# A change to a kernel

A Trainium2 kernel in raw Bass. Each change is traced through the code before it is run; then its result is given, and at the end why.

## The kernel

This version passes the check below. Parts that the changes do not touch are left out, as marked.

~~~python
from contextlib import ExitStack
import concourse.bass as bass
from concourse import mybir
F32 = mybir.dt.float32
F32R = mybir.dt.float32r
BF16 = mybir.dt.bfloat16
U32 = mybir.dt.uint32
ALU = mybir.AluOpType
ACT = mybir.ActivationFunctionType
AX = mybir.AxisListType
ds = bass.ds
P = 128
B, S, D = 16, 256, 128
N = B * S
NT = N // P
TB = S // P
EPS = 1e-5
H0, HD0 = 16, 8
H1, HD1 = 8, 16
E = 8
# ... lines 21 to 26 stand in the diff
NEG = -1e30
GH = 4
G0 = B * H0 // GH
G1 = B * H1 // GH
MIDDLE = 4
GPB0 = H0 // GH
RING = 8
PAIRS = RING // 2
# ... lines 35 to 37 left out
NB = N // BLK
TPB = BLK // P
# ... lines 40 to 43 left out
def build(nc, a, out):
    ctx = ExitStack()
    with ctx:
        def sb(name, shape, dt=F32, where=ctx):
            return where.enter_context(nc.sbuf_tensor(name, shape, dt))
        def sem(name):
            return ctx.enter_context(nc.semaphore(name))
        def dram(name, shape, dt=F32):
            return nc.dram_tensor(name, shape, dt, kind="Internal").ap()
        qk_parts = dram("qk_parts", [B, 2, 3, P, S], BF16)
# ... lines 54 to 62 stand in the diff
        before = sb("before", [P, P], BF16)
        ones_h = sb("ones_h", [P, P], BF16)
        moments = sb("moments", [P, NT, 2])
# ... lines 66 to 77 left out
        rank_e = sb("rank_e", [P, 2, E])
        eps = sb("eps", [P, 1])
        warm = sb("warm", [P, 1])
        rb1_s = sb("rb1_s", [P, H1])
# ... lines 82 to 88 stand in the diff
        w_k = sb("w_k", [P, P], where=era)
# ... lines 90 to 96 stand in the diff
        r_a = sb("r_a", [P, 2, NT, E], where=era)
        r_b = sb("r_b", [P, 2, NT, E], where=era)
        r_s = sb("r_s", [P, 8, 2, NT], where=era)
        rank = sb("rank", [P, NT, E], where=era)
# ... lines 101 to 111 stand in the diff
        wv_tok = sb("wv_tok", [P, 2, TB, D], where=era)
        wvn = sb("wvn", [P, 2, S], where=era)
        rden = sb("rden", [P, 2, TB, GH], where=era)
# ... lines 115 to 119 left out
        with ExitStack() as part:
            tables = sb("tables", [P, 3, P], where=part)
            stats = sb("stats", [P, 4, TB, 6], where=part)
            mom0 = sb("mom0", [P, 4, TB, 2], where=part)
            xn_ring = sb("xn_ring", [P, 4, TB, D], where=part)
# ... lines 125 to 127 left out
        with ExitStack() as part:
            stats1 = sb("stats1", [P, NT, 6], where=part)
            o_ring = sb("o_ring", [P, 2, S], where=part)
            probs = sb("probs", [P, 2, 3, 512], where=part)
        era.close()
        era = ExitStack()
        x_hl = sb("x_hl", [P, 2, N], where=era)
        w1_h = sb("w1_h", [P, E, FH1], where=era)
        w1_l = sb("w1_l", [P, E, FH1], where=era)
        w_raw = sb("w_raw", [P, 2, FH1], where=era)
        w1_first = sb("w1_first", [P, FH1], where=era)
        gT = sb("gT", [P, 2 * P], where=era)
        with ExitStack() as part:
            logits1 = sb("logits1", [P, NT, E], where=part)
            gam = sb("gam", [P, 2, S], where=part)
            v1 = sb("v1", [P, NT, H1, HD1], where=part)
            sg = sb("sg", [P, NT, D], where=part)
# ... lines 145 to 149 left out
            order = sb("order", [P, NT, E, E], where=part)
# ... lines 151 to 175 left out
        ps = ctx.enter_context(nc.psum_tensor("ps", [P, 8, 512], F32))
        x_in = [sem(f"x_in{c}") for c in range(len(ARRIVE) - 1)]
        w_in, late_in, experts_in = sem("w_in"), sem("late_in"), sem("experts_in")
        zeroed = sem("zeroed")
# ... lines 180 to 187 left out
        kept = [sem(f"kept{v}") for v in range(4)]
# ... lines 189 to 203 left out
        out_done = sem("out_done")
        scattered, expert_rows, xgt_mm, xgt_put = (sem(n) for n in ("scattered", "expert_rows", "xgt_mm", "xgt_put"))
# ... lines 206 to 211 stand in the diff
        p1_mm = sem("p1_mm")
        qk1_mm, qk1_scaled, qk1_hi, qk1_res, qk1_mid, qk1_lo = (
# ... lines 214 to 232 left out
        def num(g): return g[0] * RING + g[1]
        def div(g, by): return g[0] * (RING // by) + g[1] // by
        def plus(g, k): return g[0], g[1] + k
        def at(g, size): return g[1] % size
        def known(g): return isinstance(g[0], int)
# ... lines 238 to 252 left out
        def past(g, n):
            return not known(g) or num(g) >= n
# ... lines 255 to 258 left out
        def within(g, total):
            return not known(g) or num(g) < total
        def wait_kept(eng, times):
            for v in range(4):
                eng.wait_ge(kept[v], times * 16 * B // 4)
# ... lines 264 to 292 left out
        EARLY, LATE = slice(0, NT * 3 // 4), slice(NT * 3 // 4, NT)
        TAIL0 = 4
        TAIL1 = 7
        SUMS = 5
        PARTS = 8
        GATES = G1 + 1
        def ps_t(u): return ps[:, 4 * u, 0:S]
        def ps_qk(u): return ps[:, 4 * u + 1, :]
        def ps_v(u): return ps[:, 4 * u + 3, 0:TB * (D + E)].rearrange("p (t c) -> p t c", t=TB)
        def ps_s(c): return ps[:, c, :]
        def ps_st(c): return ps[:, 3 + c, :]
        def ahead_of_all(g): return known(g) and num(g) == 1
        ps_o = ps[:, 6, 0:S]
        ps_tok = ps[:, 6, S:2 * S]
        ps_wv = ps[:, 7, P:P + S]
        ps_m = ps[0:2 * GH, 7, 0:P]
        def ps_count(n): return ps[:, 6 + n, S:2 * S]
        qk_rows = qk_parts.rearrange("b c i (d a h) t -> b c (i d) a (h t)", d=HD0, a=2)
        @block.sync
        def _(sp):
# ... lines 313 to 319 stand in the diff
            def keep_parts(b, v):
                sp.wait_ge(qk_lo, b + 1 + CREDIT)
                sp.dma_start(qk_parts[ds(b, 1)].rearrange("o c i p t -> p (o c i) t"), qk_p[:, v, :, :, :].rearrange("p c i t -> p (c i) t"))\
                  .then_inc(qk_stored[v], 16)
            def load_pair(b, half, r):
                rows = 3 * HD0
                src = qk_rows[ds(b, 1), 1, :, half].rearrange("o r c -> (o r) c")
                sp.dma_start(k_st[0:R0, r, :, :].rearrange("p h t -> p (h t)"), src.unsqueeze(1).broadcast_to([rows, 3, 2 * GH * S]))\
                  .then_inc(stack_in[r], 16)
                src = qk_rows[ds(b, 1), 0, :, half].rearrange("o (i d) c -> (o d) i c", d=HD0)
                for j in range(3):
# ... lines 331 to 337 stand in the diff
            def load_expert(which, e):
                w, name = expert_weights[which]
                sp.dma_start(w[:, ds(e, 1), :, :], a[name][:, ds(e, 1), :, :]).then_inc(experts_in, 16)
            def keep0(b, v):
# ... lines 342 to 348 stand in the diff
            for b in range(4):
                keep0(b, b)
# ... lines 351 to 360 left out
            def move_max(g):
                r = at(g, RING)
                sp.wait_ge(mneg_done, num(g) + 1)
                sp.dma_start(q_st[R0:R0 + 1, r // 2, (r % 2) * GH:(r % 2) * GH + GH, :]
                             .rearrange("o h (t q) -> o (h t) q", t=TB),
                             m_neg[:, r % 4, :]).then_inc(mrow_in[r % 4], 16)
# ... lines 367 to 375 stand in the diff
                    load_pair(div(far, GPB0), at(far, GPB0) // 2, at(far, RING) // 2)
            run_slots(sp, G0, slot, lambda: None, peel=2)
            sp.wait_ge(x1_done, 2)
            sp.dma_start(gam[:, :, :], a["gam"]).then_inc(late_in, 16)
# ... lines 380 to 389 left out
            def keep_x(b, v):
                sp.wait_ge(xl_put, b + 1 + CREDIT)
                sp.dma_start(x_hl[:, :, ds(b * S, S)], xr[:, v, :, :]).then_inc(kept[v], 16)
# ... lines 393 to 398 left out
            def load_queries(b, r, loaded):
                rows = 3 * HD1
# ... lines 401 to 404 left out
            def load_keys(b, r, loaded):
                rows = 3 * HD1
                for first, end, parts in ((0, 2, 3), (2, 3, 2)):
                    src = qk1_rows[ds(b, 1), 1, first * HD1:end * HD1].rearrange("o d c -> (o d) c")
                    n = (end - first) * HD1
                    sp.dma_start(k1_st[first * rows:first * rows + n * parts, ds(r, 1), :, :].rearrange("p o h t -> p (o h t)"),
                                 src.unsqueeze(1).broadcast_to([n, parts, H1 * S])).then_inc(loaded, 16)
# ... lines 412 to 457 left out
            def load_gate(j, e):
                sp.dma_start(gate_b[:, e, :], gate_rows[e:e + 1, ds(j * BLK, BLK)].broadcast_to([P, BLK])).then_inc(gate_in[e], 16)
# ... lines 460 to 482 left out
        def _(pool):
# ... lines 484 to 488 left out
            nc.gpsimd.memset(v_ring[:, :, :, :, :], 1.0).then_inc(zeroed, 1)
            nc.gpsimd.memset(ones_h[:, :], 1.0).then_inc(zeroed, 1)
# ... lines 491 to 502 stand in the diff
            run_sequences(pool, low0)
            def put_values(b, u):
# ... lines 505 to 511 left out
            def scatter(first, end):
                for t in range(first, min(end, NT)):
                    for c in range(2):
# ... lines 515 to 531 stand in the diff
            scatter(0, FIRST)
            for b in range(B - 1):
                if b + 2 < B:
                    pool.wait_ge(pv_done, (b + 1) * GPB0)
# ... lines 536 to 558 stand in the diff
                nc.gpsimd.tensor_tensor(qk1_p[:, v, :, 2, :], qk1_rest[:, u, :, :], qk1_p[:, v, :, 1, :], ALU.subtract).then_inc(qk1_lo, 1)
                pool.wait_ge(sg_put, b + 1)
                nc.gpsimd.tensor_tensor(sg[:, ds(b * TB, TB), :], sg[:, ds(b * TB, TB), :],
                                        gn_b[:, :].unsqueeze(1).broadcast_to([P, TB, D]), ALU.add).then_inc(sg_done, 1)
# ... lines 563 to 575 left out
            def step(b, u, e):
# ... lines 577 to 579 left out
                if more(b, -1) and (not isinstance(b, int) or b >= 1):
                    pool.wait_ge(z_a, b)
                    tiles = z[:, 1 - u % 2, :, :]
                    nc.gpsimd.tensor_tensor(tiles, tiles, gn_w[:, :].unsqueeze(1).broadcast_to([P, TB, D]), ALU.mult).then_inc(z_b, 1)
                    pool.wait_ge(z_b, b)
                    nc.gpsimd.tensor_tensor(tiles, tiles, sg[:, ds((b - 1) * TB, TB), :], ALU.add).then_inc(z_done, 1)
# ... lines 586 to 601 left out
            with pool.Fori(1, 3) as ii:
                for u in range(4):
                    step(ii * 4 + u, u, ii * 2 + u // 2)
                    tiles = ds((ii * 4 + (u - 4)) * (NT // PARTS), NT // PARTS)
                    nc.gpsimd.tensor_tensor(order[:, tiles, :, :], order[:, tiles, :, :],
                                            p1[:, tiles, :].unsqueeze(2).broadcast_to([P, NT // PARTS, E, E]), ALU.mult).then_inc(gates_done, 1)
# ... lines 608 to 611 left out
            def add_expert(j, e):
                pool.wait_ge(yv, j * E + e + 1)
                if e:
                    if e > 1:
                        pool.wait_ge(summed, j * (E - 1) + e - 1)
                    nc.gpsimd.tensor_tensor(acc[:, :], acc[:, :], yt[:, e % 2, :], ALU.add).then_inc(summed, 1)
# ... lines 618 to 627 left out
        def _(act):
            for dst, name in ((ident[:, :], "ident"), (w_q[:, :], "w_q"), (w_k[:, :], "w_k"), (w_vr[:, :], "w_vr"), (rb0[:, :], "rb0")):
                act.dma_start(dst, a[name]).then_inc(w_in, 16)
# ... lines 631 to 661 left out
            def negate_max(g):
                act.wait_ge(mtr_done, num(g) + 1)
                if past(g, 4):
                    act.wait_ge(mrow_in[at(g, 4)], div(g, 4) * 16)
                nc.scalar.activation(m_neg[:, at(g, 4), :], ps_m, ACT.Copy, scale=-1.0).then_inc(mneg_done, 1)
            def evacuate(g):
# ... lines 668 to 670 left out
                nc.scalar.activation(o_ring[:, at(g, 2), :], ps_o, ACT.Copy).then_inc(o_evac, 1)
# ... lines 672 to 680 left out
            def slot(g, late=False):
# ... lines 682 to 693 left out
                if known(g) and num(g) == 1:
                    act.wait_ge(pick_d, 1)
                    nc.scalar.activation(r_s[:, 1, 0, :], r_s[:, 0, 0, :], ACT.Exp).then_inc(pick_e, 1)
            def middle():
                for c in range(SLOTS // 512):
                    act.wait_ge(xgt_mm, c + 1)
                    nc.scalar.activation(xgT[:, c * 512:(c + 1) * 512], ps[:, c, :], ACT.Copy).then_inc(xgt_put, 1)
# ... lines 701 to 709 left out
            def put_down(e):
                act.wait_ge(down_mm, e + 1)
                nc.scalar.activation(y_sb[:, 2 * e:2 * e + 2, :].rearrange("p c d -> p (c d)"), ps[:, 4 + e % 2, 0:2 * D], ACT.Copy)\
                  .then_inc(y_put, 1)
            run_slots(act, G0, slot, middle, peel=2, tail=TAIL0)
            def deviation1(n, tiles):
                act.wait_ge(var_ready, B + n)
                nc.scalar.activation(std[:, tiles], var[:, tiles], ACT.Sqrt).then_inc(std_ready, 1)
# ... lines 718 to 727 left out
            def high_x(b, v):
                act.wait_ge(tr_done, B + b + 1)
                act.wait_ge(p1_mm, b + 1)
                act.wait_ge(kept[v], filled(b, v, 16) + 16 * B // 4)
# ... lines 732 to 762 left out
            def hidden_unit(j, m):
# ... lines 764 to 767 left out
                nc.scalar.activation(r32(f_h[:, m % 4, :]), ps[:, m % 4, :], ACT.Relu).then_inc(f_hi, 1)
            def put_heads(g):
# ... lines 770 to 774 left out
                if past(g, 8):
                    act.wait_ge(z_a, div(g, 2) - 3)
# ... lines 777 to 780 left out
                if past(g, 4):
                    act.wait_ge(ss_done, div(g, 2) - 1)
                nc.scalar.activation(sq[:, u, :, g[1] % 2 * GH * HD1:(g[1] % 2 + 1) * GH * HD1]
                                     .rearrange("p t (h d) -> p t h d", h=GH), heads, ACT.Square).then_inc(ret_put, 1)
            def evacuate1(g):
# ... lines 786 to 788 left out
                nc.scalar.activation(o1_ring[:, at(g, 2), :], ps_o1, ACT.Copy).then_inc(o1_evac, 1)
            act.wait_ge(lg1_put, B + CREDIT)
            def slot(g, late=False):
                u = at(g, 2)
                if known(g) and num(g) == 1:
                    for v in range(3):
                        act.wait_ge(kept[v], 2 * 16 * B // 4)
# ... lines 796 to 819 left out
                if known(g) and num(g) == GATES:
                    act.wait_ge(gt_mm, 1)
                    nc.scalar.activation(gT[:, :], ps_at1, ACT.Copy).then_inc(gt_put, 1)
# ... lines 823 to 842 left out
        def _(dve):
# ... lines 844 to 846 left out
            def variance_of(b, v):
# ... lines 848 to 850 left out
                nc.vector.tensor_scalar(var[:, v * TB:(v + 1) * TB], mom0[:, v, :, 1], EPS, None, ALU.add).then_inc(var_ready, 1)
# ... lines 852 to 854 left out
            def normalise0(b, v):
                dve.wait_ge(rstd_ready, b + 1)
                for t in range(TB):
                    nc.vector.tensor_scalar(xn_ring[:, v, t, :], x[:, ds(b * TB + t, 1), :].rearrange("p o c -> p (o c)"),
                                            mom0[:, v, t, 0:1], rstd[:, v * TB + t:v * TB + t + 1], ALU.subtract, ALU.mult).then_inc(xn_ready, 1)
# ... lines 860 to 864 left out
            def parts0(b, v):
# ... lines 866 to 868 left out
                nc.vector.tensor_tensor(logits0[:, ds(b * TB, TB), :], ps_v(v % 2)[:, :, D:D + E],
                                        rb0[:, :].unsqueeze(1).broadcast_to([P, TB, E]), ALU.add).then_inc(lg_put, 1)
# ... lines 871 to 874 left out
                if more(b, 3):
# ... lines 876 to 878 left out
                    if not isinstance(b, int) or b >= 1:
                        dve.wait_ge(tr_done, b)
                        dve.wait_ge(kept[(v + 3) % 4], filled(b + 3, (v + 3) % 4, 16))
                    normalise0(b + 3, (v + 3) % 4)
# ... lines 883 to 889 stand in the diff
            for first in (0, 2):
                dve.wait_ge(x_in[first // 2], 16)
                for b in (first, first + 1):
# ... lines 893 to 895 left out
                for b in range(first, min(first + 2, 3)):
# ... lines 897 to 902 left out
            def then(instruction):
                step[0] += 1
                instruction.then_inc(routed, 1)
                dve.wait_ge(routed, step[0])
            by_expert = [P, NT, E]
            dve.wait_ge(lg_put, B + CREDIT)
            def mark_best(c):
                left = r_b[:, 0, :, :] if c else logits0[:, :, :]
                if c:
                    then(nc.vector.scalar_tensor_tensor(out=left, in0=picked[:, 0, :, :], scalar=-3e38, in1=logits0[:, :, :],
                                                        op0=ALU.mult, op1=ALU.add))
                best = r_s[:, 2 + c, 0, :]
                then(nc.vector.tensor_reduce(best, left, AX.X, ALU.max))
                then(nc.vector.tensor_tensor(r_a[:, 0, :, :], left, best.unsqueeze(2).broadcast_to(by_expert), ALU.is_equal))
            def pick_first(c):
                then(nc.vector.tensor_tensor(r_a[:, 1, :, :], r_a[:, 0, :, :], rank_e[:, 1, :].unsqueeze(1).broadcast_to(by_expert), ALU.mult))
                then(nc.vector.tensor_reduce(r_s[:, 4, 0, :], r_a[:, 1, :, :], AX.X, ALU.max))
                last = nc.vector.tensor_tensor(picked[:, c, :, :], r_a[:, 1, :, :], r_s[:, 4, 0, :].unsqueeze(2).broadcast_to(by_expert), ALU.is_equal)
                then(last)
                if c:
                    nc.vector.tensor_tensor(chosen[:, :, :], picked[:, 0, :, :], picked[:, 1, :, :], ALU.add).then_inc(counted, 1)
                    nc.vector.tensor_tensor(r_s[:, 0, 0, :], r_s[:, 3, 0, :], r_s[:, 2, 0, :], ALU.subtract).then_inc(pick_d, 1)
            ahead, totals, so_far = r_b[:, 0, :, :], r_a[:, 0, :, :], r_a[:, 1, :, :]
            def take_counts():
                dve.wait_ge(counted, 2)
# ... lines 928 to 934 stand in the diff
                    scan = nc.vector.tensor_tensor_scan(so_far[:, :, e], ones_t[:, :], totals[:, :, e], 0.0, ALU.mult, ALU.add)
                then(scan)
                then(nc.vector.tensor_tensor(r_b[:, 1, :, :], so_far, totals, ALU.subtract))
                then(nc.vector.tensor_tensor(rank[:, :, :], ahead, r_b[:, 1, :, :], ALU.add))
            def pick_places():
                for c in range(2):
                    nc.vector.tensor_tensor(r_a[:, c, :, :], picked[:, c, :, :], rank[:, :, :], ALU.mult)
                    last = nc.vector.tensor_tensor(r_b[:, c, :, :], picked[:, c, :, :], rank_e[:, 0, :].unsqueeze(1).broadcast_to(by_expert), ALU.mult)
                then(last)
            def index_in():
                nc.vector.tensor_reduce(place, r_a[:, :, :, :], AX.X, ALU.add)
# ... lines 946 to 958 stand in the diff
                then(nc.vector.reciprocal(pick_p[:, 0, :], r_s[:, 2, 0, :]))
                then(nc.vector.tensor_tensor(pick_p[:, 1, :], r_s[:, 1, 0, :], pick_p[:, 0, :], ALU.mult))
            def centre_values():
                w_v = w1_raw[:, 2 * P:3 * P].rearrange("p (h d) -> p h d", h=H1)
                then(nc.vector.tensor_reduce(rb1_s[:, 0:H1], w_v, AX.X, ALU.add))
                then(nc.vector.scalar_tensor_tensor(out=w_v, in0=rb1_s[:, 0:H1].unsqueeze(2).broadcast_to([P, H1, HD1]), scalar=-1.0 / HD1,
                                                    in1=w_v, op0=ALU.mult, op1=ALU.add))
            def split_layer1(parts, src):
                hi, lo = parts
                then(nc.vector.tensor_copy(r32(hi[:, :]), src))
# ... lines 969 to 972 left out
            def row_max_first(g):
                dve.wait_ge(s_done, num(g) + 1)
                if past(g, 2):
                    dve.wait_ge(mtr_done, num(g) - 1)
                first = 3 if ahead_of_all(g) else 0
                nc.vector.tensor_reduce(m8[:, at(g, 2), :, 0], ps[:, first, :].rearrange("p (h k) -> p h k", h=GH), AX.X, ALU.max)
            def row_max_second(g):
                first = 3 if ahead_of_all(g) else 0
# ... lines 981 to 988 left out
            def variance_of(tiles):
                dve.wait_ge(x1_done, tiles.stop // (NT // 8))
                for t in range(tiles.start, tiles.stop):
                    nc.vector.bn_aggr(moments[:, t, :], stats1[:, t, :]).then_inc(moments_done, 1)
                dve.wait_ge(moments_done, NT + tiles.stop)
                nc.vector.tensor_scalar(var[:, tiles], moments[:, tiles, 1], EPS, None, ALU.add).then_inc(var_ready, 1)
            def slot(g, late=False):
                if known(g) and num(g) == 1:
                    take_counts()
                if within(plus(g, 3), G0):
                    row_max_first(plus(g, 3))
                if past(g, 2) and within(plus(g, -2), G0):
                    divide(plus(g, -2))
                if within(plus(g, 3), G0):
                    row_max_second(plus(g, 3))
                if known(g) and num(g) == 0:
                    pick_first(1)
                if known(g) and num(g) == 3:
                    count_ahead()
# ... lines 1008 to 1025 stand in the diff
                if k == 0 and past(g, 8):
                    dve.wait_ge(wv_mm, div(g, GPB0) - 1)
                heads = ps_tok.rearrange("p (t h r) -> p t h r", t=TB, h=GH)
                nc.vector.reciprocal(rden[:, at(g, 2), :, :], heads[:, :, :, HD0]).then_inc(inverted, 1)
                dve.wait_ge(inverted, num(g) + 1)
                nc.vector.tensor_tensor(wv_tok[:, u, :, k * GH * HD0:(k + 1) * GH * HD0].rearrange("p t (h d) -> p t h d", h=GH),
                                        heads[:, :, :, 0:HD0], rden[:, at(g, 2), :, :].unsqueeze(3).broadcast_to([P, TB, GH, HD0]), ALU.mult).then_inc(wv_put, 1)
            def add_attention(b):
                dve.wait_ge(wo_mm, b + 1)
                tiles = x[:, ds(b * TB, TB), :]
                nc.vector.tensor_tensor(tiles, tiles, ps_wv.rearrange("p (t c) -> p t c", t=TB), ALU.add).then_inc(x_attn, 1)
# ... lines 1037 to 1054 stand in the diff
                    tile = ds(k * (NT // 8) + v, 1)
# ... lines 1056 to 1061 stand in the diff
                        dve.wait_ge(gated, e)
                    nc.vector.tensor_tensor(act_t[:, :, :].rearrange("p c t -> p (c t)"), ps[:, 2 + e % 2, :],
                                            act_s[:, :, :].rearrange("p c t -> p (c t)"), ALU.mult).then_inc(gate_s, 1)
# ... lines 1065 to 1067 left out
                    nc.vector.tensor_tensor(act_g[:, e % 2, :, :].rearrange("p c t -> p (c t)"), ps[:, e % 2, :],
                                            act_t[:, :, :].rearrange("p c t -> p (c t)"), ALU.mult).then_inc(gated, 1)
# ... lines 1070 to 1075 left out
            run_slots(dve, G0, slot, middle, peel=2, tail=TAIL0)
            def shift_of(n, tiles):
                dve.wait_ge(std_ready, B + n)
                nc.vector.reciprocal(rstd[:, tiles], std[:, tiles]).then_inc(rstd_ready, 1)
                dve.wait_ge(rstd_ready, B + 2 * n - 1)
                nc.vector.scalar_tensor_tensor(out=shift[:, tiles], in0=moments[:, tiles, 0], scalar=-1.0, in1=rstd[:, tiles],
                                               op0=ALU.mult, op1=ALU.mult).then_inc(rstd_ready, 1)
            shift_of(1, EARLY)
            def normalise(b, u):
                t = b * TB
                nc.vector.tensor_scalar(xn1_ring[:, u, 0, :], x[:, ds(t, 1), :].rearrange("p o c -> p (o c)"),
                                        moments[:, ds(t, 1), 0], rstd[:, ds(t, 1)], ALU.subtract, ALU.mult).then_inc(xn_ready, 1)
# ... lines 1088 to 1091 left out
            normalise(0, 0)
            normalise(1, 1)
            dve.wait_ge(tr_done, B + 1)
# ... lines 1095 to 1101 stand in the diff
                nc.vector.tensor_tensor(qk1_rest[:, v % 2, :, :], qk1_s[:, v % 2, :, :], qk1_p[:, v, :, 0, :], ALU.subtract).then_inc(qk1_res, 1)
            def parts(b, v):
                u = v % 2
                dve.wait_ge(qk1_mm, b + 1)
                dve.wait_ge(qk1_res, b + 1)
                nc.vector.tensor_tensor(qk1_s[:, u, :, :], ps_qk1(u).rearrange("p (c t) -> p c t", c=2), gam[:, :, :], ALU.mult).then_inc(qk1_scaled, 1)
# ... lines 1108 to 1111 left out
                nc.vector.tensor_tensor(logits1[:, ds(b * TB, TB), :], p1_both(u)[:, :, 2 * D:PROJ1],
                                        rb1[:, :].unsqueeze(1).broadcast_to([P, TB, E]), ALU.add).then_inc(lg1_put, 1)
# ... lines 1114 to 1132 left out
            def slot(g, late=False):
                u = at(g, 2)
                if known(g) and num(g) == 1:
                    for v in range(2):
                        dve.wait_ge(kept[v], 2 * 16 * B // 4)
                if within(g, G1):
# ... lines 1139 to 1141 left out
                    nc.vector.tensor_tensor(sc[:, u, 0:2, :].rearrange("p c (h t) -> p (c h) t", h=GH),
                                            ps[:, 3 * u:3 * u + 2, :].rearrange("p c (h t) -> p (c h) t", h=GH),
                                            upto[:, :].unsqueeze(1).broadcast_to([P, 2 * GH, P]), ALU.mult).then_inc(masked, 1)
# ... lines 1145 to 1152 left out
                if b is not None:
# ... lines 1154 to 1159 left out
                    nc.vector.tensor_tensor(z[:, v, :, :].rearrange("p t (h d) -> p t h d", h=H1),
                                            ret[:, (g[1] - 5) // 2 % 4, :, :].rearrange("p t (h d) -> p t h d", h=H1),
                                            rs1[:, v, :, :].unsqueeze(3).broadcast_to([P, TB, H1, HD1]), ALU.mult).then_inc(z_a, 1)
                b, v = due(g, 8), half_ring(g, 8)
                if b is not None:
                    dve.wait_ge(at_put, b + 1)
                    tiles = x[:, ds(b * TB, TB), :]
                    nc.vector.tensor_tensor(tiles, tiles, at1_ring[:, v, :, :], ALU.add).then_inc(x_attn, 1)
# ... lines 1168 to 1210 left out
            def sum_before(k):
                tiles = slice(k * NT // SUMS, (k + 1) * NT // SUMS)
                dve.wait_ge(gates_done, 1 + -(-tiles.stop * PARTS // NT))
# ... lines 1214 to 1216 left out
            def keep_experts():
# ... lines 1218 to 1220 left out
                nc.vector.tensor_tensor(gates[:, :, :], up_to, p1[:, :, :], ALU.mult).then_inc(gates_done, 1)
            run_slots(dve, G1, slot, tail=TAIL1)
            def gate_expert(j, e):
# ... lines 1224 to 1232 left out
                nc.vector.scalar_tensor_tensor(out=acc[:, :] if e == 0 else yt[:, e % 2, :], in0=ps[:, 4 + e % 2, :], scalar=b2[:, e:e + 1],
                                               in1=gate_b[:, e, :], op0=ALU.add, op1=ALU.mult).then_inc(yv, 1)
            def finish(j):
                dve.wait_ge(acc_turned, j + 1)
                tiles = x[:, ds(j * TPB, TPB), :]
                nc.vector.tensor_tensor(tiles, tiles, ps[:, 6, :].rearrange("p (t c) -> p t c", t=TPB), ALU.add).then_inc(x2_done, 1)
# ... lines 1239 to 1255 left out
            nc.vector.tensor_tensor(acc[:, :], acc[:, :], yt[:, (E - 1) % 2, :], ALU.add).then_inc(summed, 1)
            finish(NB - 1)
        @block.tensor
        def _(pe):
# ... lines 1260 to 1284 left out
            def scores(g):
                r = at(g, RING)
                qs, ks = (st[:, r // 2, (r % 2) * GH:(r % 2) * GH + GH, :] for st in (q_st, k_st))
                if r % 2 == 0:
                    pe.wait_ge(stack_in[r // 2], div(g, RING) * 64 + 64)
                dst = ps_st if ahead_of_all(g) else ps_s
                if past(g, 2):
                    pe.wait_ge(max_done, 1 if known(g) and num(g) == 2 else num(g))
# ... lines 1293 to 1304 left out
            def turn_max(g):
# ... lines 1306 to 1308 left out
                if g[1] % GPB0 == 1 and past(g, 9):
                    pe.wait_ge(wvn_done, div(plus(g, -9), GPB0) + 1)
                if g[1] % GPB0 == 2 and past(g, 10):
                    pe.wait_ge(x_attn, div(plus(g, -10), GPB0) + 1)
                nc.tensor.transpose(ps_m, m8[:, at(g, 2), :, :].rearrange("p h t -> p (h t)"), ident[:, :]).then_inc(mtr_done, 1)
            def scores_t(g):
# ... lines 1315 to 1325 left out
                pe.wait_ge(mrow_in[r % 4], div(g, 4) * 16 + 16)
# ... lines 1327 to 1333 left out
            def weigh(g):
                k, u = at(g, GPB0), at(g, RING) // GPB0
                pe.wait_ge(exp_done, num(g) + 1)
                if k == 0:
                    pe.wait_ge(v_here, div(g, GPB0) + 1)
# ... lines 1339 to 1387 left out
            def turn_heads(b, u):
                pe.wait_ge(wv_put, b * GPB0 + GPB0)
                if not isinstance(b, int) or b >= 1:
                    pe.wait_ge(x_attn, b)
                for t in range(TB):
                    last = nc.tensor.transpose(ps_wv[:, t * P:(t + 1) * P], wv_tok[:, u, t, :], ident[:, :])
                last.then_inc(wv_mm, 1)
            def attention_out(b, u):
                pe.wait_ge(wvn_done, b + 1)
                for t in range(TB):
                    last = nc.tensor.matmul(ps_wv[:, t * P:(t + 1) * P], wvn[:, u, t * P:(t + 1) * P], w_o[:, :], start=True, stop=True)
                last.then_inc(wo_mm, 1)
            def middle():
                n = MIDDLE * RING
                pe.wait_ge(experts_in, 2 * E * 16)
                pe.wait_ge(expert_rows, 16)
# ... lines 1404 to 1410 stand in the diff
                def up(e):
                    if e >= 2:
                        pe.wait_ge(gated, e - 1)
                    for m, bank in ((0, e % 2), (1, 2 + e % 2)):
                        for c in range(2):
                            last = nc.tensor.matmul(ps[:, bank, c * CAP:(c + 1) * CAP], w_up[:, e, m, c * P:(c + 1) * P],
                                                    xgT[:, e * CAP:(e + 1) * CAP], start=True, stop=True)
                    last.then_inc(up_mm, 1)
                def down(e):
                    pe.wait_ge(gated, e + 1)
                    if e >= 2:
                        pe.wait_ge(y_put, e - 1)
                    for t in range(CAP // P):
                        for c in range(2):
                            last = nc.tensor.matmul(ps[:, 4 + e % 2, t * D:(t + 1) * D], act_g[:, e % 2, c, t * P:(t + 1) * P],
# ... lines 1426 to 1432 left out
                pe.wait_ge(y_put, E)
# ... lines 1434 to 1466 left out
            def scores1(g):
                r, u = at(g, RING), at(g, 2)
                qs, ks = (st[:, r // 2, u * GH:(u + 1) * GH, :] for st in (q1_st, k1_st))
                if r % 2 == 0:
                    pe.wait_ge(stack1_in[r // 2], div(g, RING) * 80 + 80)
# ... lines 1472 to 1479 left out
            def weigh1(g, projected=None):
# ... lines 1481 to 1485 left out
                if not known(g):
                    pe.wait_ge(v1_here, div(g, 2) - 2)
# ... lines 1488 to 1520 left out
            def slot(g, late=False):
# ... lines 1522 to 1529 left out
                if b is not None:
                    pe.wait_ge(o1_evac, G1 if not within(plus(g, -2), G1) else num(g) - 1)
# ... lines 1532 to 1552 left out
                if b is not None:
                    pe.wait_ge(z_done, b + 1)
                    pe.wait_ge(ret_put, G1 if not within(plus(g, -3), G1) else num(g) - 2)
# ... lines 1556 to 1607 left out
def prepare(inputs, np):
    i = {k: np.ascontiguousarray(v) for k, v in inputs.items()}
    at = np.arange(P)
    tables = np.zeros((P, 3, P), np.float32)
# ... lines 1612 to 1616 left out
    place = np.arange(S)
    gam = np.stack([np.tile(gamma[:, None] ** k, (HD1, 1)) for k in (place[None, :], -place[None, :])], axis=1)
    def rows(v):
        return np.ascontiguousarray(np.broadcast_to(v, (P,) + v.shape))
    def by_depth(w, heads):
        return np.ascontiguousarray(w.reshape(P, heads, -1).transpose(0, 2, 1).reshape(P, P))
    def diagonal(w):
        m = np.zeros((H1, HD1, H1, HD1), np.float32)
# ... lines 1625 to 1628 left out
    return {
        "h": np.ascontiguousarray(i["L0_attn_h"].reshape(NT, P, D).transpose(1, 0, 2)),
        "ident": np.eye(P, dtype=np.float32),
        "tables": tables,
        "upto": (at[:, None] <= at[None, :]).astype(np.float32),
        "w_q": by_depth(qvk[:, 0:D], H0),
        "w_k": by_depth(qvk[:, 2 * D:3 * D], H0),
# ... lines 1636 to 1641 stand in the diff
        "w1_raw": np.concatenate([by_depth(diagonal(i["L1_attn_Wq"]), H1), by_depth(diagonal(i["L1_attn_Wk"]), H1),
                                  diagonal(i["L1_attn_Wv"]), i["L1_attn_W1"], i["L1_ffn_Wr"]], axis=1),
        "w2_a": i["L1_attn_W2"],
        "gn_w": rows(i["L1_attn_gn_w"]),
        "gn_b": rows(i["L1_attn_gn_b"]),
        "rb1": rows(i["L1_ffn_br"]),
        "gam": gam.astype(np.float32),
        "w1_e": np.concatenate([i["L1_ffn_b1"][None], i["L1_ffn_W1"].transpose(1, 0, 2)[1:]], axis=0),
        "w1_first": np.concatenate([np.zeros((1, E, FH1), np.float32), np.broadcast_to(i["L1_ffn_W1"][:, 0], (P - 1, E, FH1))], axis=0),
        "w2_e": np.ascontiguousarray(i["L1_ffn_W2"].reshape(E, FC, P, D).transpose(2, 0, 1, 3).reshape(P, E, FC * D)),
        "b2": np.ascontiguousarray(i["L1_ffn_b2"].T),
    }
~~~

## The check

Each version is built for the chip and then run in the instruction-level simulator with its race detector on. The run must end, and the outputs must be finite and agree with the reference within bounds. A version can fail by a data race, a semaphore race, a deadlock, NaN or inf, wrong values, a read of memory that it has not written, or a refusal by the build. The simulator fills memory that was never written with NaN and refuses most reads of bytes that still belong to an earlier tile. The race detector takes semaphore waits and drains, with what follows from them, as order. Queue order serves between TensorE's matmuls and transposes, except in the row-tile case below; on another engine it does not order a compute instruction's write after an earlier compute instruction's read, whatever the distance. It also counts as data races, when nothing orders them, two engines on one PSUM bank and 32-partition quadrant, reads included; two matmuls from different row tiles of one tiling mode into one bank and quadrant; and two Pool instructions in which different Q7 cores both read or both write the same 16 partitions, the cores being counted from each operand's start partition. A wait on an engine's compute instruction covers its earlier compute instructions. Most reads of SBUF or PSUM bytes last written under another tensor's name are refused, padding included.

## Change 1, to the kernel above

~~~diff
--- before.py
+++ after.py
@@ -21,6 +21,9 @@
 FH0 = 256
 CAP = 256
 SLOTS = E * CAP
+XW = D + 2
+NOWHERE = 1e6
+CLEARS = 8
 FH1 = 512
 FC = FH1 // P
 TOP_P = 0.8
@@ -54,9 +57,9 @@
         x = sb("x", [P, NT, D])
         ident = sb("ident", [P, P])
         upto = sb("upto", [P, P])
-        x_slots = dram("x_slots", [SLOTS, D])
+        x_slots = dram("x_slots", [SLOTS, XW])
         gate_rows = dram("gate_rows", [E, N])
-        y_slots = dram("y_slots", [SLOTS + P, D])
+        y_tok = dram("y_tok", [2 * N, D])
         ident_h = sb("ident_h", [P, P], BF16)
         mask_qk = sb("mask_qk", [P, P], BF16)
         mask_kq = sb("mask_kq", [P, P], BF16)
@@ -82,7 +85,7 @@
         gates = sb("gates", [P, NT, E])
         pick_p = sb("pick_p", [P, 2, NT])
         era = ExitStack()
-        xn = sb("xn", [P, NT, D], where=era)
+        xn = sb("xn", [P, NT, XW], where=era)
         v_all = sb("v_all", [P, NT, H0, HD0], where=era)
         logits0 = sb("logits0", [P, NT, E], where=era)
         w_q = sb("w_q", [P, P], where=era)
@@ -90,7 +93,9 @@
         w_vr = sb("w_vr", [P, D + E], where=era)
         rb0 = sb("rb0", [P, E], where=era)
         w_o = sb("w_o", [P, D], where=era)
-        zero = sb("zero", [P, D], where=era)
+        zero = sb("zero", [P, 512], where=era)
+        empty_row = sb("empty_row", [P, XW], where=era)
+        ids = sb("ids", [P, NT], where=era)
         w_up = sb("w_up", [P, E, 2, FH0], where=era)
         w_dn = sb("w_dn", [P, E, 2, D], where=era)
         picked = sb("picked", [P, 2, NT, E], where=era)
@@ -101,11 +106,12 @@
         chosen = sb("chosen", [P, NT, E], BF16, where=era)
         ones_t = sb("ones_t", [P, NT], where=era)
         slot_in = sb("slot_in", [P, 2, NT], U32, where=era)
-        slot_out = sb("slot_out", [P, 2, NT], U32, where=era)
-        y_more = sb("y_more", [P, NT, D], where=era)
-        xg = y_more[:, 0:SLOTS // P, :]
-        xgT = y_more[:, SLOTS // P:NT, :].rearrange("p t c -> p (t c)")
-        y_sb = xg
+        tok_out = sb("tok_out", [P, SLOTS // P], U32, where=era)
+        at_once = sb("at_once", [P, SLOTS // P * XW + SLOTS], where=era)
+        xg = at_once[:, 0:SLOTS // P * XW].rearrange("p (c d) -> p c d", d=XW)
+        xgT = at_once[:, SLOTS // P * XW:]
+        y_sb = at_once[:, 0:SLOTS].rearrange("p (c d) -> p c d", d=D)
+        y_more = at_once[:, 0:NT * D].rearrange("p (c d) -> p c d", d=D)
         act_s = sb("act_s", [P, 2, FH0], where=era)
         act_t = sb("act_t", [P, 2, FH0], where=era)
         act_g = sb("act_g", [P, 2, 2, FH0], where=era)
@@ -206,6 +212,7 @@
         up_mm, sig_done, gate_s, gated, down_mm, y_put = (sem(n) for n in ("up_mm", "sig_done", "gate_s", "gated", "down_mm", "y_put"))
         routed, counted, indexed, pick_d, pick_e = (sem(n) for n in ("routed", "counted", "indexed", "pick_d", "pick_e"))
         gathered = [sem(f"gathered{u}") for u in range(2)]
+        cleared, y_out = sem("cleared"), sem("y_out")
         x1_half = sem("x1_half")
         mixed = sem("mixed")
         xh_put, xl_put = sem("xh_put"), sem("xl_put")
@@ -313,7 +320,7 @@
             for c, part_in in enumerate(x_in):
                 tiles = slice(ARRIVE[c] * TB, ARRIVE[c + 1] * TB)
                 sp.dma_start(x[:, tiles, :], a["h"][:, tiles, :]).then_inc(part_in, 16)
-            for dst, name in ((tables[:, :, :], "tables"), (rank_e[:, :, :], "rank_e"), (w_o[:, :], "w_o"),
+            for dst, name in ((tables[:, :, :], "tables"), (rank_e[:, :, :], "rank_e"), (ids[:, :], "ids"), (w_o[:, :], "w_o"),
                               (w1_raw[:, :], "w1_raw"), (upto[:, :], "upto"), (w2_a[:, :], "w2_a"), (gn_w[:, :], "gn_w"),
                               (gn_b[:, :], "gn_b"), (rb1[:, :], "rb1"), (b2[:, :], "b2")):
                 sp.dma_start(dst, a[name]).then_inc(late_in, 16)
@@ -331,7 +338,7 @@
                     sp.dma_start(q_st[j * rows:(j + 1) * rows, r, :, :].rearrange("p h t -> p (h t)"), src).then_inc(stack_in[r], 16)
             def keep_xn(b, v):
                 sp.wait_ge(xn_ready, (b + 1) * TB)
-                sp.dma_start(xn[:, ds(b * TB, TB), :], xn_ring[:, v, :, :]).then_inc(kept[v], 16)
+                sp.dma_start(xn[:, ds(b * TB, TB), 0:D], xn_ring[:, v, :, :]).then_inc(kept[v], 16)
             for b in range(3):
                 keep_xn(b, b)
             expert_weights = ((w_up, "w_up"), (w_dn, "w_dn"))
@@ -342,7 +349,7 @@
                 if more(b, 3):
                     keep_xn(b + 3, (v + 3) % 4)
                 if isinstance(b, int) and b - (B - 4) in (0, 1):
-                    sp.wait_ge(zeroed, 6)
+                    sp.wait_ge(zeroed, 8)
                     sp.wait_ge(qk_stored[0], 32)
                     load_pair(0, b % 2, b % 2)
                 keep_parts(b, v)
@@ -367,9 +374,23 @@
             for n in range(2):
                 move_max((0, n))
                 load_pair(1, n, 2 + n)
+            def clear(c):
+                rows = y_tok.rearrange("(p r) d -> p (r d)", p=P).rearrange("p (c n k) -> p c n k", c=CLEARS, k=512)
+                sp.dma_start(rows[:, c], zero[:, :].unsqueeze(1).broadcast_to([P, 2 * N * D // P // CLEARS // 512, 512])).then_inc(cleared, 16)
+            def bring_experts(k, u):
+                sp.wait_ge(y_out, SLOTS // P * 16)
+                for c, y in enumerate((xn, y_more)):
+                    sp.dma_start(y[:, ds(k * (NT // 8), NT // 8), 0:D],
+                                 y_tok[ds(k * (N // 8) + c * N, N // 8)].rearrange("(t p) d -> p t d", p=P)).then_inc(gathered[u], 16)
             def slot(g, late=False):
                 if within(plus(g, 2), G0):
                     move_max(plus(g, 2))
+                if known(g) and 0 <= num(g) - 2 < CLEARS:
+                    clear(num(g) - 2)
+                if late and g[1] % GPB0 == 0:
+                    bring_experts(div(plus(g, -(MIDDLE + 1) * RING), GPB0), g[1] // GPB0 % 2)
+                if known(g) and num(g) >= RING * MIDDLE and g[1] % GPB0 == 2:
+                    bring_experts((num(g) - (G0 - RING)) // GPB0 + 6, g[1] // GPB0 % 2)
                 if g[1] % 2 == 1 and within(plus(g, 7), G0):
                     far = plus(g, 7)
                     sp.wait_ge(st_done, num(g) + 1)
@@ -491,12 +512,13 @@
             nc.gpsimd.memset(zero[:, :], 0.0).then_inc(zeroed, 1)
             nc.gpsimd.memset(ones_t[:, :], 1.0).then_inc(zeroed, 1)
             nc.gpsimd.memset(eps[:, :], EPS).then_inc(zeroed, 1)
-            pool.wait_ge(zeroed, 5)
+            nc.gpsimd.memset(empty_row[:, 0:D], 0.0).then_inc(zeroed, 1)
+            nc.gpsimd.memset(empty_row[:, D:XW], NOWHERE).then_inc(zeroed, 1)
+            pool.wait_ge(zeroed, 7)
             nc.gpsimd.memset(k_st[64:P, :, :, :], 1.0).then_inc(zeroed, 1)
-            pool.wait_ge(zeroed, 6)
+            pool.wait_ge(zeroed, 8)
             pool.dma_start(x_slots.rearrange("(c p) d -> p c d", p=P),
-                           zero[:, :].unsqueeze(1).broadcast_to([P, SLOTS // P, D])).then_inc(scattered, 16)
-            pool.dma_start(y_slots[SLOTS:SLOTS + P], zero[:, :]).then_inc(scattered, 16)
+                           empty_row[:, :].unsqueeze(1).broadcast_to([P, SLOTS // P, XW])).then_inc(scattered, 16)
             def low0(b, v):
                 pool.wait_ge(qk_mid, b + 1)
                 nc.gpsimd.tensor_tensor(qk_p[:, v, :, 2, :], qk_rest[:, v % 2, :, :], qk_p[:, v, :, 1, :], ALU.subtract).then_inc(qk_lo, 1)
@@ -515,17 +537,13 @@
                         pool.indirect_dma_start(out=x_slots, out_offset=bass.IndirectOffsetOnAxis(ap=slot_in[:, c, t:t + 1], axis=0),
                                                 in_=xn[:, t, :], in_offset=None, bounds_check=SLOTS - 1, oob_is_err=False)\
                             .then_inc(scattered, 16)
-            def gather(first, end):
-                for t in range(first, min(end, NT)):
-                    k = t // (NT // 8)
-                    if k >= 2 and t % (NT // 8) == 0:
-                        pool.wait_ge(gathered[k % 2], k // 2 * 16 * 2 * NT // 8)
-                    for c in range(2):
-                        pool.indirect_dma_start(out=(xn, y_more)[c][:, t, :], out_offset=None, in_=y_slots,
-                                                in_offset=bass.IndirectOffsetOnAxis(ap=slot_out[:, c, t:t + 1], axis=0))\
-                            .then_inc(gathered[k % 2], 16)
+            def give_back(e):
+                pool.wait_ge(y_put, e + 1)
+                for c in range(2 * e, 2 * e + 2):
+                    pool.indirect_dma_start(out=y_tok, out_offset=bass.IndirectOffsetOnAxis(ap=tok_out[:, c:c + 1], axis=0),
+                                            in_=y_sb[:, c, :], in_offset=None, bounds_check=2 * N - 1, oob_is_err=False).then_inc(y_out, 16)
             pool.wait_ge(indexed, 1)
-            pool.wait_ge(scattered, 32)
+            pool.wait_ge(scattered, 16)
             wait_kept(pool, 1)
             FIRST, EACH = 3, 5
             LAST = -(-(NT - FIRST) // EACH) - 1
@@ -536,23 +554,20 @@
                     put_values(b + 2, b % 2)
                 scatter(FIRST + b * EACH, FIRST + (b + 1) * EACH)
                 if b == LAST:
-                    pool.wait_ge(scattered, 32 + 16 * 2 * NT)
+                    pool.wait_ge(scattered, 16 + 16 * 2 * NT)
                     pool.dma_start(xg, x_slots.rearrange("(c p) d -> p c d", p=P)).then_inc(expert_rows, 16)
                 if b == 7:
-                    pool.wait_ge(y_put, E)
-                    pool.dma_start(y_slots[0:SLOTS].rearrange("(c p) d -> p c d", p=P), y_sb).then_inc(expert_rows, 16)
                     pool.wait_ge(indexed, 2)
-                    pool.wait_ge(expert_rows, 32)
-                    pool.wait_ge(xgt_put, SLOTS // 512)
-                if b >= 7:
-                    gather((b - 7) * EACH, (b - 6) * EACH)
+                    pool.wait_ge(cleared, CLEARS * 16)
+                    for e in range(E):
+                        give_back(e)
             for u in range(2):
-                pool.wait_ge(gathered[u], 4 * 16 * 2 * NT // 8)
+                pool.wait_ge(gathered[u], 4 * 16 * 2)
             for c, y in enumerate((xn, y_more)):
-                nc.gpsimd.tensor_tensor(y[:, LATE, :], y[:, LATE, :], pick_p[:, c, LATE].unsqueeze(2).broadcast_to([P, NT // 4, D]), ALU.mult)\
+                nc.gpsimd.tensor_tensor(y[:, LATE, 0:D], y[:, LATE, 0:D], pick_p[:, c, LATE].unsqueeze(2).broadcast_to([P, NT // 4, D]), ALU.mult)\
                     .then_inc(mixed, 1)
             pool.wait_ge(mixed, 2)
-            nc.gpsimd.tensor_tensor(xn[:, LATE, :], xn[:, LATE, :], y_more[:, LATE, :], ALU.add).then_inc(mixed, 1)
+            nc.gpsimd.tensor_tensor(xn[:, LATE, 0:D], xn[:, LATE, 0:D], y_more[:, LATE, :], ALU.add).then_inc(mixed, 1)
             def last_parts(b, v):
                 u = v % 2
                 pool.wait_ge(qk1_mid, b + 1)
@@ -883,7 +898,7 @@
                 if more(b, 4):
                     variance_of(b + 4, v)
                 if isinstance(b, int) and b == B - 4:
-                    dve.wait_ge(late_in, 10 * 16)
+                    dve.wait_ge(late_in, 11 * 16)
                     for dst, src in ((ident_h, ident[:, :]), (mask_qk, tables[:, 0, :]), (mask_kq, tables[:, 1, :]), (before, tables[:, 2, :])):
                         nc.vector.tensor_copy(dst[:, :], src).then_inc(consts_ready, 1)
                     nc.vector.memset(ps[:, 6, :], 0.0).then_inc(consts_ready, 1)
@@ -928,7 +943,8 @@
                 for n, dst in enumerate((ahead, totals)):
                     last = nc.vector.tensor_copy(dst, ps_count(n).rearrange("p (t e) -> p t e", e=E))
                 last.then_inc(counted, 1)
-            place, expert, full, row, keep = (r_s[:, k, :, :] for k in (3, 4, 5, 6, 7))
+            place, expert, full, row = (r_s[:, k, :, :] for k in (3, 4, 5, 6))
+            second = r_s[:, 7, 0, 0:SLOTS // P]
             def count_ahead():
                 dve.wait_ge(counted, 3)
                 for e in range(E):
@@ -946,13 +962,15 @@
                 then(nc.vector.tensor_reduce(expert, r_b[:, :, :, :], AX.X, ALU.add))
                 nc.vector.scalar_tensor_tensor(out=row, in0=expert, scalar=float(CAP), in1=place, op0=ALU.mult, op1=ALU.add)
                 then(nc.vector.tensor_scalar(full, place, CAP - 0.5, float(2 * SLOTS), ALU.is_gt, ALU.mult))
+                nc.vector.tensor_copy(xn[:, :, D], ids[:, :])
+                nc.vector.tensor_copy(xn[:, :, D + 1], expert[:, 1, :])
                 nc.vector.tensor_tensor(slot_in[:, :, :], row, full, ALU.add).then_inc(indexed, 1)
             def index_out():
-                dve.wait_ge(indexed, 1)
-                nc.vector.tensor_scalar(keep, place, CAP - 0.5, None, ALU.is_lt)
-                then(nc.vector.tensor_scalar(full, row, float(-SLOTS), None, ALU.add))
-                then(nc.vector.tensor_tensor(row, full, keep, ALU.mult))
-                nc.vector.tensor_scalar(slot_out[:, :, :], row, float(SLOTS), None, ALU.add).then_inc(indexed, 1)
+                dve.wait_ge(expert_rows, 16)
+                then(nc.vector.tensor_tensor(second.rearrange("p (e u) -> p e u", e=E), xg[:, :, D + 1].rearrange("p (e u) -> p e u", e=E),
+                                             rank_e[:, 0, :].unsqueeze(2).broadcast_to([P, E, SLOTS // P // E]), ALU.is_equal))
+                nc.vector.scalar_tensor_tensor(out=tok_out[:, :], in0=second, scalar=float(N), in1=xg[:, :, D], op0=ALU.mult, op1=ALU.add)\
+                    .then_inc(indexed, 1)
             def weigh_experts():
                 dve.wait_ge(pick_e, 1)
                 then(nc.vector.tensor_scalar(r_s[:, 2, 0, :], r_s[:, 1, 0, :], 1.0, None, ALU.add))
@@ -1008,18 +1026,16 @@
                     pick_places()
                 if known(g) and num(g) == 4:
                     index_in()
-                if known(g) and num(g) == 8:
-                    index_out()
                 if known(g) and num(g) == 10:
                     weigh_experts()
+                if g[1] % GPB0 == 3 and past(g, 7):
+                    add_attention(div(plus(g, -7), GPB0))
+                if late and within(g, G0) and g[1] % GPB0 >= 2:
+                    add_expert(div(plus(g, -(MIDDLE + 1) * RING), GPB0), g[1] // GPB0 % 2, g[1] % GPB0 - 2)
+                if late and within(g, G0) and g[1] % GPB0 == 3:
+                    stats_of(div(plus(g, -(MIDDLE + 1) * RING), GPB0))
                 if known(g) and num(g) == G0 - 1:
                     variance_of(EARLY)
-                if g[1] % GPB0 == 3 and past(g, 7):
-                    add_attention(div(plus(g, -7), GPB0))
-                if late and within(g, G0) and g[1] % GPB0 < 2:
-                    add_expert(div(plus(g, -(MIDDLE + 1) * RING), GPB0), g[1] // GPB0 % 2, g[1] % GPB0)
-                if late and within(g, G0) and g[1] % GPB0 == 2:
-                    stats_of(div(plus(g, -(MIDDLE + 1) * RING), GPB0))
             def divide(g):
                 k, u = at(g, GPB0), at(g, RING) // GPB0
                 dve.wait_ge(o_turned, num(g) + 1)
@@ -1037,18 +1053,18 @@
             def add_expert(k, u, c):
                 if c == 0:
                     dve.wait_ge(x_attn, k * 2 + 2)
-                    dve.wait_ge(gathered[u], (k - u) * 64 + 128)
+                    dve.wait_ge(gathered[u], (k - u) * 16 + 32)
                 for v in range(NT // 8):
                     tile = ds(k * (NT // 8) + v, 1)
                     row = x[:, tile, :].rearrange("p o c -> p (o c)")
-                    nc.vector.scalar_tensor_tensor(out=row, in0=(xn, y_more)[c][:, tile, :].rearrange("p o c -> p (o c)"),
+                    nc.vector.scalar_tensor_tensor(out=row, in0=(xn, y_more)[c][:, tile, 0:D].rearrange("p o c -> p (o c)"),
                                                    scalar=pick_p[:, c, tile], in1=row, op0=ALU.mult, op1=ALU.add).then_inc(x1_half, 1)
                 dve.wait_ge(x1_half, k * (NT // 4) + (c + 1) * (NT // 8))
             def add_mixed(k):
                 dve.wait_ge(mixed, 3)
                 dve.wait_ge(x_attn, k * 2 + 2)
                 tiles = slice(k * NT // 8, (k + 1) * NT // 8)
-                nc.vector.tensor_tensor(x[:, tiles, :], x[:, tiles, :], xn[:, tiles, :], ALU.add).then_inc(x1_half, 1)
+                nc.vector.tensor_tensor(x[:, tiles, :], x[:, tiles, :], xn[:, tiles, 0:D], ALU.add).then_inc(x1_half, 1)
                 dve.wait_ge(x1_half, LATE.start * 2 + k - 5)
             def stats_of(k):
                 for v in range(NT // 8):
@@ -1056,6 +1072,7 @@
                     last = nc.vector.bn_stats(stats1[:, tile, :].rearrange("p o c -> p (o c)"), x[:, tile, :].rearrange("p o c -> p (o c)"))
                 last.then_inc(x1_done, 1)
             def middle():
+                index_out()
                 for e in range(E):
                     dve.wait_ge(sig_done, e + 1)
                     if e >= 1:
@@ -1095,7 +1112,7 @@
             normalise(2, 0)
             low_x(0, 0)
             low_x(1, 1)
-            dve.wait_ge(late_in, 11 * 16)
+            dve.wait_ge(late_in, 12 * 16)
             def rest1(b, v):
                 dve.wait_ge(qk1_hi, b + 1)
                 dve.wait_ge(qk1_lo, b + 1)
@@ -1404,7 +1421,7 @@
                 pe.wait_ge(max_done, n + 3)
                 pe.wait_ge(exp_done, n)
                 for c in range(SLOTS // P):
-                    last = nc.tensor.transpose(ps[:, c // 4, c % 4 * P:(c % 4 + 1) * P], xg[:, c, :], ident[:, :])
+                    last = nc.tensor.transpose(ps[:, c // 4, c % 4 * P:(c % 4 + 1) * P], xg[:, c, 0:D], ident[:, :])
                     if c % 4 == 3:
                         last.then_inc(xgt_mm, 1)
                 pe.wait_ge(xgt_put, SLOTS // 512)
@@ -1636,6 +1653,7 @@
         "w_vr": np.concatenate([qvk[:, D:2 * D], i["L0_ffn_router_w"].T], axis=1),
         "w_o": i["L0_attn_Wo"],
         "rb0": rows(i["L0_ffn_router_b"]),
+        "ids": (at[:, None] + P * np.arange(NT)[None, :]).astype(np.float32),
         "rank_e": rows(np.stack([ex, E - ex]).astype(np.float32)),
         "w_up": np.ascontiguousarray(np.stack([i["L0_ffn_W"], i["L0_ffn_V"]], axis=1).transpose(2, 0, 1, 3)),
         "w_dn": np.ascontiguousarray(i["L0_ffn_W_out"].reshape(E, 2, P, D).transpose(2, 0, 1, 3)),
~~~

### Trace

1. The hunks, in order.
- Constants XW=130, NOWHERE=1e6, CLEARS=8.
- DRAM: x_slots rows widen to 130; y_slots is replaced by y_tok [8192, 128].
- SBUF: xn rows widen to 130. zero becomes 512 wide; empty_row and ids are new. tok_out replaces slot_out. at_once holds xg, xgT, y_sb and y_more.
- Semaphores cleared and y_out are added.
- SP: an ids load, keep_xn to 0:D, zeroed 8, clear(c), bring_experts.
- Pool: two memsets, wider initial fill, give_back in place of gather, new waits on scattered and gathered, LATE slices to 0:D.
- DVE: late_in counts, two columns written in index_in, a new index_out moved to middle, add_expert and stats_of moved to slots 2 and 3 of four, the gathered wait rescaled, variance_of(EARLY) moved.
- PE: transpose reads xg[:, c, 0:D].
- prepare: ids.

2. Space. xn +256 B, zero +1536, empty_row 520, ids 128, tok_out against slot_out -192, at_once 16512 against 16384 = +128. The growth is 2376 B per partition. The total cannot be formed from the printed lines.

3. Counts. `zeroed`: v_ring, ones_h, zero, ones_t, eps give 5, empty_row gives 7, k_st gives 8. The waits 7 and 8 fit. `late_in`: the SP list had ten loads and now has eleven, so 11*16 fits; gam makes twelve. `scattered`: one fill (16) plus 64 scatters gives 16 + 16*2*NT. Other waits on these semaphores may stand in lines left out.

4. Are the slot rows complete before they are scattered? Columns 0:D come from keep_xn and are covered by `wait_kept(pool, 1)`. Columns D and D+1 come from two DVE copies ahead of the instruction that increments indexed, so `pool.wait_ge(indexed, 1)` covers them. `expert` is finished by `then`. `ids` is covered by late_in 176. Empty slots hold zeros and 1e6. Closed.

5. Token numbers. Slot chunk c belongs to expert c//2, which matches "p (e u)" with u=2. If column D+1 equals the expert, second=1 and the row is id+4096; otherwise it is id. An empty slot gives 1e6, above 8191, and is dropped. A token beyond CAP is never scattered and its y_tok row stays zero. Values are exact in fp32. This rests on rank_e[:, 0] holding 0..7, which `np.stack([ex, E - ex])` suggests.

6. clear. 8192 floats per partition = 8 * 2 * 512; the source broadcast is [128, 2, 512]. SP issues them at slots 2 to 9, and pool waits cleared 128 before give_back. Closed.

7. The overlay. ACT writes y_sb over xg after down_mm. PE reaches down(e) after gated, which DVE raises after index_out in middle, so both DVE reads of xg are over; the transposes precede on PE. bring_experts writes y_more (floats 0..4095, across xgT) after y_out 256. That needs 16 give_back DMAs, all y_put and therefore all up matmuls. xn is rewritten after the scatters through scattered → expert_rows → middle. Closed.

8. Could the later index_out deadlock? DVE middle waits expert_rows 16, issued by pool at b=5 after pv_done 24. Middle stands at slot 32. Pool at b=7 waits pv_done 32, indexed 2, cleared and y_put, none of which waits on y_out. SP first waits y_out at slot 40. No cycle is seen.

9. DVE late slots. add_expert(k, u, 0) runs at slot 40+4k+2, c=1 at 40+4k+3, then stats_of(k). x1_half after (k, c) is 8k+4(c+1), as waited. x_attn at slot 62 (k=5) needs 12 and has 14. At slot 63 stats_of(5) now precedes variance_of(EARLY), which needs x1_done 6. Closed.

10. gathered. Each bring adds 32 to gathered[u]. k=0, 2, 4, 6 raise gathered[0] to 32, 64, 96, 128; the odd k do the same on gathered[1]. DVE waits (k-u)*16+32: 32, 32, 64, 64, 96, 96. Can a later bring's increments meet an earlier wait? The removed gather had `pool.wait_ge(gathered[k % 2], ...)` before reuse; bring_experts has only the y_out wait, which is already met after the first.

11. Order supplied by other waits. Before its bring, SP slot g does move_max(g+2), which waits mneg_done g+3. That follows ACT's negate, PE's turn_max and DVE's row_max(g+2), which is in DVE slot g-1.
- k=2: SP slot 48 follows DVE slot 47; the wait for k=0 is in DVE slot 42. Ordered.
- k=4: SP slot 56 follows DVE slot 55; the wait for k=2 is in slot 50. Ordered.
- k=5: SP slot 60 follows DVE slot 59; the wait for k=3 is in slot 54. Ordered.

12. The last ring. `known(g) and num(g) >= RING * MIDDLE and g[1] % GPB0 == 2` gives at 58: (58-56)//4+6 = 6, u=0; at 62: 7, u=1.
- k=4 is issued at SP slot 56 and waited (gathered[0] >= 96) at DVE slot 58. k=6 is issued at SP slot 58, behind only row_max(60) of DVE slot 57.
- k=5 is issued at SP slot 60 and waited (gathered[1] >= 96) at DVE slot 62. k=7 is issued at SP slot 62, where move_max(64) is outside G0. The last such wait was for row_max(63), in DVE slot 60.
The st_done wait is gone too, since `within(plus(g, 7), G0)` fails from slot 57.

13. Could the path through PE or ACT reach past DVE's wait in slot 58? row_max_first(62) in DVE slot 59 waits mtr_done 61, which is turn_max(60); turn_max(60) therefore cannot depend on that slot. x_attn 14 also comes only at slot 59. No printed line restores the order. ACT's slot is left out in part.

14. Does one queue order the increments? The Trainium skill's DMA page says that completion is not FIFO per issuing engine, and that with two DMAs in flight on one semaphore a wait can pass on the later one's early increments. While k=4 is partly landed, increments of k=6 can make 96, and DVE then reads tiles of xn or y_more not yet landed. The suspicion stands.

15. Ring 4: if run_slots makes it known, slots 34 and 38 would bring k=0 and 1 a second time. That routine is left out, so nothing rests on it.

16. Weighing. Routing, overlay and clearing close. The fault met is on gathered[0] at k=4 against k=6, repeated on gathered[1] at k=5 against k=7. The wait for 96 can be met by different increments, and the structure does not depend on timing. The unordered read of landed rows is the consequence, a data race that ranks behind. A semaphore race is expected.

Verdict before the run: it fails with a semaphore race (chance of passing: 14 in 100).

### Result

The version failed with a data race.

~~~text
RaceCondition: Single-core race (core 0)
WRITE(xn) without proper synchronization with prior op WRITE(xn) that updates gathered0 to 16, but this WRITE only waited on gathered0 >= 0. Both are SDMA packets (numbered per (queue, engine) ring, over the whole run, in the order their producers registered them): prior is packets on HWDGE queue of SP (qSPDynamicHW) engines 0,1,2,3,4,5,6,7,8,9,10,11,12,13,14,15 (#192 on engine 0); current is packets on HWDGE queue of SP (qSPDynamicHW) engines 0,1,2,3,4,5,6,7,8,9,10,11,12,13,14,15 (#214 on engine 0): same ring (engine 0), but no packet from #192 up to (not including) #214 carries DMB or WB, an [cut]
Prior Instruction I-456 :  SP DMACopy wait:S[y_out]>=256 out=[dt.float32@xn_set:[[4160, 128], [130, 4], [1, 128]]] in=[dt.float32@y_tok_set:[[128, 128], [16384, 4], [1, 128]]] queue=qSPDynamicHW mode=Copy oob_is_err=True cce_op=AluOpType.bypass single_packet=False ant_dge_precooked=True  update:S[gathered0]+=16
Current Instruction I-518 :  SP DMACopy out=[dt.float32@xn_set:R[SP_tmp_510][[4160, 128], [130, 4], [1, 128]], R64[SP_bcreg0_lo:SP_bcreg0_hi]] in=[dt.float32@y_tok_set:R[SP_tmp_516][[128, 128], [16384, 4], [1, 128]], R64[SP_bcreg0_lo:SP_bcreg0_hi]] queue=qSPDynamicHW mode=Copy oob_is_err=True cce_op=AluOpType.bypass single_packet=False ant_dge_precooked=True  update:S[gathered0]+=16
~~~

## Trying a fix

Step 15: I-456, static, brings `k=0` from slot 34 and raises `gathered0` to 16; I-518 likely repeats it at slot 40. `num(g) >= RING * MIDDLE` must admit only the last ring. Step 12's refill overlap also needs a wait on `gathered[u]`.

~~~diff
--- before.py
+++ after.py
@@ -380,4 +380,5 @@
             def bring_experts(k, u):
                 sp.wait_ge(y_out, SLOTS // P * 16)
+                sp.wait_ge(gathered[u], (k - u) * 16)
                 for c, y in enumerate((xn, y_more)):
                     sp.dma_start(y[:, ds(k * (NT // 8), NT // 8), 0:D],
@@ -390,5 +391,5 @@
                 if late and g[1] % GPB0 == 0:
                     bring_experts(div(plus(g, -(MIDDLE + 1) * RING), GPB0), g[1] // GPB0 % 2)
-                if known(g) and num(g) >= RING * MIDDLE and g[1] % GPB0 == 2:
+                if known(g) and num(g) >= G0 - RING and g[1] % GPB0 == 2:
                     bring_experts((num(g) - (G0 - RING)) // GPB0 + 6, g[1] // GPB0 % 2)
                 if g[1] % 2 == 1 and within(plus(g, 7), G0):
~~~

Only slots 58 and 62 now add brings, so each `k` from 0 to 7 comes once and each semaphore ends at 128, as Pool waits. The new wait, 0, 32, 64 or 96, puts each bring's increments after those that DVE's wait counts. It needs only earlier DMAs, so no cycle is seen. The main risk is the shifted `era` layout meeting layer 1's tensors in lines left out. Chance of passing: 73 in 100.

The patched version failed with a data race.

~~~text
RaceCondition: Single-core race (core 0)
WRITE(x_hl) without proper synchronization with prior op WRITE(xn) that updates gathered1 to 112, but this WRITE only waited on gathered1 >= 96. Both are SDMA packets (numbered per (queue, engine) ring, over the whole run, in the order their producers registered them): prior is packets on HWDGE queue of SP (qSPDynamicHW) engines 0,1,2,3,4,5,6,7,8,9,10,11,12,13,14,15 (#277 on engine 0); current is packets on HWDGE queue of SP (qSPDynamicHW) engines 0,1,2,3,4,5,6,7,8,9,10,11,12,13,14,15 (#282 on engine 0): same ring (engine 0), but no packet from #277 up to (not including) #282 carries DMB or WB [cut]
[cut]
~~~

### A second try, on top of the first

The run shows the first fault gone and another, which it hid, in view. The prior write is the `k=7` bring into `xn`, raising `gathered1` to 112; the current one writes `x_hl`, ordered only behind 96. The message is cut before the instructions; the writer of `x_hl` is `keep_x`. `x_hl` reopens the era at likely the offset of `xn`. Its second half starts at byte 16384 of a partition, where `xn` ended before. With `XW` it ends at 16640, so tile 31, bytes 16120 to 16632, meets the second half of batch 0, kept while Pool may still mix. The returned rows need the old span back. A view `y_first` over the first `NT * D` floats supplies it without space; a wait in `keep_x` would hold batch 0 behind the mixing.

~~~diff
--- before.py
+++ after.py
@@ -87,4 +87,5 @@
         era = ExitStack()
         xn = sb("xn", [P, NT, XW], where=era)
+        y_first = xn[:, :, :].rearrange("p t c -> p (t c)")[:, 0:NT * D].rearrange("p (t c) -> p t c", c=D)
         v_all = sb("v_all", [P, NT, H0, HD0], where=era)
         logits0 = sb("logits0", [P, NT, E], where=era)
@@ -381,5 +382,5 @@
                 sp.wait_ge(y_out, SLOTS // P * 16)
                 sp.wait_ge(gathered[u], (k - u) * 16)
-                for c, y in enumerate((xn, y_more)):
+                for c, y in enumerate((y_first, y_more)):
                     sp.dma_start(y[:, ds(k * (NT // 8), NT // 8), 0:D],
                                  y_tok[ds(k * (N // 8) + c * N, N // 8)].rearrange("(t p) d -> p t d", p=P)).then_inc(gathered[u], 16)
@@ -565,9 +566,9 @@
             for u in range(2):
                 pool.wait_ge(gathered[u], 4 * 16 * 2)
-            for c, y in enumerate((xn, y_more)):
+            for c, y in enumerate((y_first, y_more)):
                 nc.gpsimd.tensor_tensor(y[:, LATE, 0:D], y[:, LATE, 0:D], pick_p[:, c, LATE].unsqueeze(2).broadcast_to([P, NT // 4, D]), ALU.mult)\
                     .then_inc(mixed, 1)
             pool.wait_ge(mixed, 2)
-            nc.gpsimd.tensor_tensor(xn[:, LATE, 0:D], xn[:, LATE, 0:D], y_more[:, LATE, :], ALU.add).then_inc(mixed, 1)
+            nc.gpsimd.tensor_tensor(y_first[:, LATE, :], y_first[:, LATE, :], y_more[:, LATE, :], ALU.add).then_inc(mixed, 1)
             def last_parts(b, v):
                 u = v % 2
@@ -1059,5 +1060,5 @@
                     tile = ds(k * (NT // 8) + v, 1)
                     row = x[:, tile, :].rearrange("p o c -> p (o c)")
-                    nc.vector.scalar_tensor_tensor(out=row, in0=(xn, y_more)[c][:, tile, 0:D].rearrange("p o c -> p (o c)"),
+                    nc.vector.scalar_tensor_tensor(out=row, in0=(y_first, y_more)[c][:, tile, 0:D].rearrange("p o c -> p (o c)"),
                                                    scalar=pick_p[:, c, tile], in1=row, op0=ALU.mult, op1=ALU.add).then_inc(x1_half, 1)
                 dve.wait_ge(x1_half, k * (NT // 4) + (c + 1) * (NT // 8))
@@ -1066,5 +1067,5 @@
                 dve.wait_ge(x_attn, k * 2 + 2)
                 tiles = slice(k * NT // 8, (k + 1) * NT // 8)
-                nc.vector.tensor_tensor(x[:, tiles, :], x[:, tiles, :], xn[:, tiles, 0:D], ALU.add).then_inc(x1_half, 1)
+                nc.vector.tensor_tensor(x[:, tiles, :], x[:, tiles, :], y_first[:, tiles, :], ALU.add).then_inc(x1_half, 1)
                 dve.wait_ge(x1_half, LATE.start * 2 + k - 5)
             def stats_of(k):
~~~

The brings now end at byte 16384, clear of the second half of `x_hl`. The bytes from 16384 to 16640 hold only rows whose scatters end before `expert_rows`, hence before any bring. Tiles of the view overlap other tiles of `xn`, but all scatters are over by then. The remaining risk is the rest of the shifted era: `v_all` and `at_once` meet layer 1's tensors at new offsets, and some of their writers are left out. Chance of passing: 72 in 100.

The patched version passed the check.

The pass bears out both overlaps as the faults reported; the patched version was not run on a chip. The patch cures them and keeps the change. No run tested the wait on `gathered[u]` alone: it is needed for k=6 and 7, gives up their overlap with k=4 and 5, and repeats order that step 11 found for k=2, 4 and 5 and that holds for k=3 in the same way. "The brings now end at byte 16384" holds for `y_first` only; `y_more` lies in `at_once`. That I-518 stands in slot 40, that `x_hl` starts at the offset of `xn` and that `keep_x` wrote it rest partly on left-out lines.

## Why change 1 failed

Within one DMA ring a later write is not ordered after an earlier write; the race detector's message applies that rule, and the Trainium skill's DMA page likewise asks for a completion wait. Before the change `gather` read each tile back once, with its own wait on `gathered` before a semaphore was reused.

The second fault follows the same rule across two names: bytes that pass to a new tensor need an order after the last access under the old one. Until `xn` grew, its 128-float rows ended exactly where the second half of `x_hl` starts, so the first batch's second half never met a row brought late.

A chip would be exposed too (not run). The duplicate writes carry equal data, but they add 32 to each semaphore. DVE's 64 for k=2 is then met by slots 34 and 40, its 96 for k=4 by 34, 40 and 48, and Pool's 128 without k=6. Tiles can be read before they land.

The trace in hindsight. Step 15 went wrong. It computed the second bring of k=0 and 1 at slots 34 and 38, then set it aside: "nothing rests on it". The printed code said more. `late` is a Python flag, `plus(g, -(MIDDLE + 1) * RING)` makes ring 5 the first late ring, and middle stands before slot 32. Ring 4 therefore cannot share a loop body with the late rings, and a lone ring with plain numbers was the natural reading. The guard's constant, which admits that ring besides the last one, should have been tested against the formula's 6 and 7.

Step 8's "SP first waits y_out at slot 40" is false; I-456 carries that wait at slot 34. Step 10's totals of 32, 64, 96, 128 omit the extra 32, which lifts each of the two semaphores to 160.

Step 2 counted the 256 bytes that `xn` gains, and step 7 closed its rewriting, but neither set the longer tensor against `x_hl`, which the next era opens first.

Step 16 expected a semaphore race with k=4 against k=6 as the fault met; the first run stopped on the pair that step 15 had set aside. The fault of steps 12 to 14 was not reported in any run. The patched version does not have it, since SP waits for the earlier bring on the same semaphore before it issues the next.

To carry over. When a guard selects unrolled slots for a copy with a computed block index, evaluate the index at every slot the guard admits and compare it with the blocks other branches bring. A repeated DMA copy that no wait or drain orders after the first races with it, and if it raises the same semaphore it inflates the totals that later waits rely on. When a tensor's rows widen, compare its new end with the tensors that later reuse its bytes.
